# A change to a kernel

A Trainium2 kernel in raw Bass. Each change is traced through the code before it is run; then its result is given, and at the end why.

## The inputs

The reference program's inputs, by name, type and shape:

~~~text
x: float32 [8, 256, 128]
ctx_768: float32 [8, 512, 96]
mask_BxS2_bf1: bool [8, 512]
g_xattn: float32 [4]
g_ffn: float32 [4]
L0_xattn_Wq: float32 [128, 128]
L0_xattn_bq: float32 [128]
L0_xattn_Wk: float32 [96, 128]
L0_xattn_bk: float32 [128]
L0_xattn_Wv: float32 [96, 128]
L0_xattn_bv: float32 [128]
L0_xattn_Wo: float32 [128, 128]
L0_xattn_bo: float32 [128]
L0_ffn_W_exp: float32 [128, 512]
L0_ffn_b_exp: float32 [512]
L0_ffn_up_weights: float32 [9, 256, 2, 2]
L0_ffn_up_bias: float32 [512]
L0_ffn_down_weights: float32 [9, 256, 2, 2]
L0_ffn_W_con: float32 [512, 128]
L0_ffn_b_con: float32 [128]
L0_ffn_down_bias: float32 [128]
L1_xattn_Wq: float32 [128, 1024]
L1_xattn_Wk: float32 [96, 1024]
L1_xattn_Wv: float32 [96, 1024]
L1_xattn_Wo: float32 [1024, 128]
L1_xattn_bo: float32 [128]
L1_xattn_q_down: float32 [128, 32]
L1_xattn_q_up: float32 [32, 1024]
L1_xattn_q_alpha: float32 [1]
L1_xattn_k_down: float32 [96, 32]
L1_xattn_k_up: float32 [32, 1024]
L1_xattn_k_alpha: float32 [1]
L1_xattn_v_down: float32 [96, 32]
L1_xattn_v_up: float32 [32, 1024]
L1_xattn_v_alpha: float32 [1]
L1_xattn_o_down: float32 [1024, 32]
L1_xattn_o_up: float32 [32, 128]
L1_xattn_o_alpha: float32 [1]
L1_xattn_Wk_ipa: float32 [96, 1024]
L1_xattn_Wv_ipa: float32 [96, 1024]
L1_ffn_w_router: float32 [128, 8]
L1_ffn_w_up: float32 [7, 128, 512]
L1_ffn_w_gate: float32 [7, 128, 512]
L1_ffn_w_down: float32 [7, 512, 128]
L1_ffn_ws_up: float32 [128, 512]
L1_ffn_ws_gate: float32 [128, 512]
L1_ffn_ws_down: float32 [512, 128]
L2_xattn_Wq: float32 [128, 1024]
L2_xattn_Wk: float32 [96, 1024]
L2_xattn_Wv: float32 [96, 1024]
L2_xattn_Wo: float32 [1024, 128]
L2_xattn_bo: float32 [128]
L2_ffn_col_emb: float32 [16, 128]
L2_ffn_gate_w1: float32 [128, 64]
L2_ffn_gate_b1: float32 [64]
L2_ffn_gate_w2: float32 [64, 16]
L2_ffn_gate_b2: float32 [16]
L2_ffn_W_cols: float32 [16, 128, 32]
L2_ffn_b_cols: float32 [16, 32]
L2_ffn_proj_w: float32 [512, 128]
L2_ffn_proj_b: float32 [128]
L2_ffn_ln_g: float32 [128]
L2_ffn_ln_b: float32 [128]
L3_xattn_Wq: float32 [128, 128]
L3_xattn_Wk: float32 [96, 128]
L3_xattn_Wv: float32 [96, 128]
L3_xattn_Wo: float32 [128, 128]
L3_ffn_Wr: float32 [128, 8]
L3_ffn_br: float32 [8]
L3_ffn_W_up: float32 [4, 128, 341]
L3_ffn_b_up: float32 [4, 341]
L3_ffn_W_down: float32 [8, 341, 128]
L3_ffn_b_down: float32 [8, 128]
~~~

## The kernel

This version passes the check below. Parts that the changes do not touch are left out, as marked.

~~~python
from contextlib import ExitStack
import numpy as np
import concourse.bass as bass
from concourse import mybir
ALU = mybir.AluOpType
ACT = mybir.ActivationFunctionType
AXX = mybir.AxisListType.X
F32 = mybir.dt.float32
F16 = mybir.dt.float16
BF16 = mybir.dt.bfloat16
U8 = mybir.dt.uint8
U32 = mybir.dt.uint32
I32 = mybir.dt.int32
P = 128
B, SQ, D = 8, 256, 128
SK, DC = 512, 96
QT = SQ // P
KC = SK // P
NT = B * QT
HEADS = 16
# ... lines 21 to 32 left out
    def sb(n, shape, dt=F32):
        return ctx.enter_context(nc.sbuf_tensor(f"{name}_{n}", shape, dt))
    def ps(n, shape, dt=F32):
        return ctx.enter_context(nc.psum_tensor(f"{name}_{n}", shape, dt))
    def sem(n):
        SEMAPHORES.append(nc.alloc_semaphore(f"{name}_{n}"))
        return SEMAPHORES[-1]
# ... lines 40 to 45 left out
LEAD = 10
STEPS = B * HEADS
PROBS = 8
CLIP_ROOM = 75.0
class Narrow:
    def __init__(self, name, clip, bias, mask, out_bias, gate, opening_fill, lead_fill, step_fill):
        self.opening_fill, self.lead_fill, self.step_fill = opening_fill, lead_fill, step_fill
        self.name, self.clip, self.bias, self.mask, self.out_bias, self.gate = name, clip, bias, mask, out_bias, gate
# ... lines 54 to 57 left out
        for key in self.bank_order():
            self.turns[key] = len(self.turns)
    def bank_uses(self, n):
        b, h = divmod(n, HEADS)
        out = []
        if h % 4 == 1 and 0 <= (n + 3) // HG < STEPS // HG:
            out.append(("MT", (n + 3) // HG))
        if 0 <= n and b + 2 < B:
            out += {0: [("XT", b + 2)], 3: [("Q", b + 2)], 12: [("K", b + 2)], 14: [("V", b + 2)]}.get(h, [])
        if 1 <= b <= B:
            out += {6: [("S", b - 1)], 8: [("R", b - 1)], 10: [("OP", b - 1)]}.get(h, [])
        return out
# ... lines 70 to 76 stand in the diff
            out += self.bank_uses(n)
        return out
# ... lines 79 to 85 stand in the diff
    with ExitStack() as ctx:
        sb, ps, sem = alloc(nc, ctx, sh.name)
        wq, wk, wv = sb("wq", [P, D]), sb("wk", [P, D]), sb("wv", [P, D])
        wo = sb("wo", [P, 2, D])
        bq = sb("bq", [P, 1])
        bo = sb("bo", [1, D]) if sh.out_bias else None
        sel = sb("sel", [P, HEADS])
        ctxb = [sb(f"ctxb{i}", [P, SK]) for i in range(2)]
        stats, mv = sb("stats", [P, NT, 6]), sb("mv", [P, NT, 2])
        lnv, rstd = sb("lnv", [P, NT]), sb("rstd", [P, NT])
        xn, xnT = sb("xn", [P, QT, D]), sb("xnT", [P, SQ])
# ... lines 97 to 111 left out
        loaded, preset, stats_ready, rstd_ready = sem("loaded"), sem("preset"), sem("stats_ready"), sem("rstd_ready")
# ... lines 113 to 117 left out
        rows_ready, max_ready = sem("rows_ready"), sem("max_ready")
        parts_step, parts_ready = sem("parts_step"), sem("parts_ready")
# ... lines 120 to 125 stand in the diff
            eng.wait_ge(bank_full, sh.turns[key] + 1)
        def been_read(eng, key):
            eng.wait_ge(bank_free, sh.turns[key] + 1)
# ... lines 129 to 131 left out
        loads = [(wk[0:DC, :], dram["Wk"]), (wv[0:DC, :], dram["Wv"])]
# ... lines 133 to 244 left out
        def _(act):
            def take(key):
                full(act, key)
                name, p = key
                if name == "XT":
                    act.copy(xnT[:, :], bank[:, 0:SQ]).then_inc(bank_free, 1)
                elif name == "Q":
                    if p:
                        act.wait_ge(q_written, 48 * p)
                    act.activation(q_hi[:, :], bank[:, 0:SQ], ACT.Identity, bias=bq[:, 0:1]).then_inc(q_hi_ready, 1)
                elif name == "K":
                    if p:
                        act.wait_ge(k_written, 16 * k_writes * p)
                    act.copy(k_hi[:, :], bank[:, :]).then_inc(k_hi_ready, 1)
                elif name == "V":
                    if p >= 3:
                        act.wait_ge(pv_ready, NG * (p - 2))
                    dst = vst[p % 3][:, :, :, :].rearrange("p c (s i j) w -> p (c s) i j w", s=2, i=2)
                    src = bank[:, :].rearrange("p (c i j d) -> p c i j d", c=2 * KC, i=2, j=HG)
                    act.copy(dst[:, :, 0, :, 0:sh.dh], src[:, :, 0])
                    act.copy(dst[:, :, 1, :, sh.dh:2 * sh.dh], src[:, :, 1]).then_inc(bank_free, 1)
            act.wait_ge(stats_ready, 2)
            act.activation(lnv[:, :], mv[:, :, 1], ACT.Ln, bias=eps[:, 0:1]).then_inc(rstd_ready, 1)
            act.wait_ge(rstd_ready, 1)
            act.activation(rstd[:, :], lnv[:, :], ACT.Exp, scale=-0.5).then_inc(rstd_ready, 1)
# ... lines 270 to 274 left out
            for n in sh.steps():
# ... lines 276 to 287 left out
                                       scale=sh.scale).then_inc(exp_ready, 1)
# ... lines 289 to 294 stand in the diff
                name, p = key
                if sh.turns[key]:
                    pe.wait_ge(bank_free, sh.turns[key])
                if name == "XT":
                    pe.wait_ge(xn_ready, p + 1)
                    for t in range(QT):
# ... lines 301 to 404 left out
        def _(dve):
            def take(key):
                full(dve, key)
                name, p = key
                if name == "Q":
                    dve.wait_ge(q_hi_ready, p + 1)
                    if p:
                        dve.wait_ge(q_written, 48 * p)
                    dve.scalar_tensor_tensor(q_lo[:, :], bank[:, 0:SQ], bq[:, 0:1], q_hi[:, :], ALU.add, ALU.subtract)\
                       .then_inc(bank_free, 1)
                elif name == "K":
                    dve.wait_ge(k_hi_ready, p + 1)
                    if p:
                        dve.wait_ge(k_written, 16 * k_writes * p)
                    dve.tensor_tensor(k_lo[:, :], bank[:, :], k_hi[:, :], ALU.subtract).then_inc(bank_free, 1)
                elif name == "MT":
                    u = p // NG
                    dst = qst[u % 3][:, p % NG, :]
                    dve.tensor_tensor(dst, bank[:, :].bitcast(F16)[:, 0:SQ], dst, ALU.add).then_inc(bank_free, 1)
                elif name == "S":
                    dve.reciprocal(r_sum[:, :], bank[:, 0:4 * HEADS]).then_inc(inverted, 1)
                    dve.wait_ge(inverted, p + 1)
                    dve.tensor_copy(r_rows[:, :, :, :].rearrange("p t s (h d) -> p (t s h) d", d=sh.dh),
                                    r_sum[:, :].unsqueeze(2).broadcast_to([P, 4 * HEADS, sh.dh])).then_inc(bank_free, 1)
                elif name == "R":
                    dve.tensor_tensor(attn[:, :, :], u_sb[:, :, :], bank[:, :].rearrange("p (s q) -> p s q", s=2),
                                      ALU.mult).then_inc(bank_free, 1)
                elif name == "OP":
# ... lines 433 to 438 stand in the diff
            else:
                dve.memset(bq[:, :], 0.0)
# ... lines 441 to 445 left out
            ins.then_inc(stats_ready, 1)
            dve.wait_ge(stats_ready, 1)
            for t in range(NT):
                ins = dve.bn_aggr(mv[:, t, :], stats[:, t, :])
            ins.then_inc(stats_ready, 1)
            dve.wait_ge(loaded, 16 * len(loads))
# ... lines 452 to 454 left out
            for n in sh.steps():
                r = n + LEAD
                if r < STEPS:
                    if r % HG == 0 and r >= 4 * HG:
                        full(dve, ("MT", r // HG - 4))
# ... lines 460 to 473 stand in the diff
R_SCALE = 2048.0
FOLDED = HEADS + 4
class Wide:
    def __init__(self, name, ipa, gate):
        self.name, self.ipa, self.gate = name, ipa, gate
        self.scale = 64 ** -0.5
        self.keys = SK - IPA if ipa else SK
        self.turns, self.hi_turns = {}, {}
        for n in self.steps():
            for key in self.mid_uses(n) + self.end_uses(n):
                self.turns[key] = len(self.turns)
# ... lines 485 to 491 stand in the diff
            out.append(("MT", (n + 1) // 2))
        return out
    def end_uses(self, n):
        out = []
        if n % 2 == 0 and 0 <= n + KEYS_LEAD < LAST_PAIR:
# ... lines 497 to 500 left out
        b, at = divmod(n, PAIRS)
# ... lines 502 to 505 left out
        if self.ipa and at == 1 and 0 <= b - 1 < B:
            out.append(("PT", b - 1))
        if at in (3, 4) and 0 <= b - 1 < B:
            out += [("R", b - 1, 2 * (at - 3)), ("R", b - 1, 2 * (at - 3) + 1)]
        if at == 6 and 0 <= b - 1 < B:
# ... lines 511 to 517 stand in the diff
        sb, ps, sem = alloc(nc, ctx, sh.name)
        wo, bo, tails, sel_sum, sel_r = ready.wo, ready.bo, ready.tails, ready.sel_sum, ready.sel_r
# ... lines 520 to 522 left out
        mv = ready.mv
        lnv, rstd = sb("lnv", [P, NT]), sb("rstd", [P, NT])
        xn = sb("xn", [P, QT, D])
# ... lines 526 to 539 left out
        if ipa:
            sel_w, g_all, g_ipa = ready.sel_w, ready.g_all, sb("g_ipa", [64, B, D])
            xnT = [sb(f"xnT{i}", [P, SQ]) for i in range(2)]
# ... lines 543 to 551 left out
        rstd_ready, xn_ready = sem("rstd_ready"), sem("xn_ready")
        bank_full, bank_free = sem("bank_full"), [sem(f"bank_free{i}") for i in range(3)]
        hi_ready = sem("hi_ready")
        rows_ready, max_ready = [sem(f"rows_ready{i}") for i in range(2)], sem("max_ready")
        parts_step, parts_ready = sem("parts_step"), sem("parts_ready")
# ... lines 557 to 563 stand in the diff
        def been_read(eng, key):
            turn = sh.turns[key]
            eng.wait_ge(bank_free[turn % 3], turn // 3 + 1)
# ... lines 567 to 637 left out
        def _(act):
            def take(key):
                name = key[0]
                if name in ("MT", "R", "OP", "SI"):
                    return
                full(act, key)
                bank, free = bank_of(key)
                if name == "XT":
                    if ipa:
                        act.copy(xnT[key[1] % 2][:, :], bank[:, 0:SQ])
                    act.copy(xnT_hi[:, :], bank[:, 0:SQ]).then_inc(hi_ready, 1)
                elif name == "K":
                    act.activation(k_hi[key[1] % 8][:, :], bank[:, :], ACT.Copy, scale=1.0 / W_SCALE).then_inc(hi_ready, 1)
                elif name == "Q":
                    act.activation(q_hi[key[1] % 4][:, :, :].rearrange("p m q -> p (m q)"), bank[:, :], ACT.Copy,
                                   scale=1.0 / W_SCALE).then_inc(hi_ready, 1)
                elif name == "V":
                    i = key[2]
                    act.activation(vst[key[1] % 3][:, 2 * i:2 * i + 2, :].rearrange("p c n -> p (c n)"), bank[:, :], ACT.Copy,
                                   scale=1.0 / W_SCALE).then_inc(free, 1)
                elif name == "PT":
                    act.copy(pt_ipa[:, :], bank[0:64, 0:SQ]).then_inc(free, 1)
# ... lines 660 to 670 left out
            act.activation(lnv[:, :], mv[:, :, 1], ACT.Ln, bias=eps[:, 0:1]).then_inc(rstd_ready, 1)
            act.wait_ge(rstd_ready, 1)
            act.activation(rstd[:, :], lnv[:, :], ACT.Exp, scale=-0.5).then_inc(rstd_ready, 1)
            for n in sh.steps():
# ... lines 675 to 687 left out
                if at == 1 and 1 <= b <= B:
                    act.wait_ge(sums_ready, b)
                    if b >= 2:
                        act.wait_ge(r_step, b - 1)
                    act.copy(sums[:, :], u_ps[:, 1, :]).then_inc(sums_taken, 1)
                if 0 <= n < LAST_PAIR:
                    exponentials(n, 1)
                if ipa and at == 5 and 0 <= b < B:
                    been_read(act, ("SI", b))
# ... lines 697 to 702 stand in the diff
                name, turn = key[0], sh.turns[key]
                if turn >= 3:
# ... lines 705 to 839 left out
        def _(dve):
            def take(key):
                name = key[0]
                if name in ("V", "PT"):
                    return
                full(dve, key)
                bank, free = bank_of(key)
                if name in ("K", "Q", "XT"):
                    dve.wait_ge(hi_ready, sh.hi_turns[key] + 1)
                if name == "XT":
                    dve.tensor_tensor(xnT_lo[:, :], bank[:, 0:SQ], xnT_hi[:, :], ALU.subtract).then_inc(free, 1)
                elif name == "K":
                    dve.scalar_tensor_tensor(k_lo[key[1] % 8][:, :], bank[:, :], 1.0 / W_SCALE, k_hi[key[1] % 8][:, :],
                                             ALU.mult, ALU.subtract).then_inc(free, 1)
                elif name == "Q":
                    hi, lo = (q[key[1] % 4][:, :, :].rearrange("p m q -> p (m q)") for q in (q_hi, q_lo))
                    dve.scalar_tensor_tensor(lo, bank[:, :], 1.0 / W_SCALE, hi, ALU.mult, ALU.subtract).then_inc(free, 1)
                elif name == "MT":
                    dve.tensor_copy(pt[key[1] % 3][:, :], bank[:, :].bitcast(F16)[:, 0:SQ]).then_inc(free, 1)
                elif name == "R":
                    at = key[1] % 2 * PAIRS + 2 * key[2]
                    u = u_sb[:, at:at + 2, :].rearrange("p m q -> p (m q)")
                    dve.scalar_tensor_tensor(u, u, 1.0 / R_SCALE, bank[:, :], ALU.mult, ALU.mult).then_inc(free, 1)
                elif name == "OP":
                    b = key[1]
                    x = x_res[:, b * QT:(b + 1) * QT, :]
                    dve.scalar_tensor_tensor(x, bank[:, 0:QT * D].rearrange("p (t n) -> p t n", t=QT),
                                             gates[:, sh.gate:sh.gate + 1], x, ALU.mult, ALU.add).then_inc(free, 1)
                elif name == "SI":
                    b = key[1]
                    flat = bank[:, 0:QT * HEADS * IPA].rearrange("p (a t) -> p a t", t=IPA)
                    dve.tensor_reduce(m_ipa[:, :], flat, AXX, ALU.max).then_inc(ipa_step, 1)
                    dve.wait_ge(ipa_step, 4 * b + 1)
                    dve.tensor_tensor(s_ipa[:, :, :], flat, m_ipa[:, :].unsqueeze(2).broadcast_to([P, QT * HEADS, IPA]),
                                      ALU.subtract).then_inc(free, 1)
# ... lines 875 to 882 left out
            def normalise(b):
                if b:
                    full(dve, ("XT", b - 1))
                for t in range(QT):
                    at = b * QT + t
# ... lines 888 to 893 stand in the diff
                dve.wait_ge(r_step, b + 1)
                dve.tensor_scalar(r_hi[:, :], r_sum[:, :], R_SCALE, None, ALU.mult).then_inc(r_ready, 1)
                dve.wait_ge(r_ready, 2 * b + 1)
                dve.scalar_tensor_tensor(r_mix[:, :], r_sum[:, :], ready.low_rows[:, 0:1], r_hi[:, :], ALU.mult, ALU.subtract)\
                   .then_inc(r_ready, 1)
            def row_max(r, t):
# ... lines 900 to 902 left out
                for hh in range(2):
                    dve.wait_ge(rows_ready[hh], 2 * r + t + 1)
# ... lines 905 to 913 left out
            dve.wait_ge(rstd_ready, 2)
            normalise(0)
            for n in sh.steps():
# ... lines 917 to 924 left out
                for key in sh.end_uses(n):
                    take(key)
                if at == 6 and 1 <= b + 2 < B:
                    normalise(b + 2)
                if ipa and at == 6 and 0 <= b < B:
# ... lines 930 to 944 stand in the diff
        xnT_ready = sem("xnT_ready")
        with nc.Block() as block:
            @block.sync
            def _(sp):
                for dst, src in loads:
                    sp.dma_start(dst, src).then_inc(loaded, 16)
                for dst, src, arrived in later:
                    sp.dma_start(dst, src).then_inc(arrived, 16)
                if loads:
# ... lines 954 to 966 stand in the diff
                                            ALU.subtract, ALU.mult)
                    if t % 4 == 3:
# ... lines 969 to 975 stand in the diff
                for k in range(NT // 4):
                    act.wait_ge(turned_ready, k + 1)
                    act.copy(xnT[:, k * 512:(k + 1) * 512], turned[k % 2][:, :, :].rearrange("p t n -> p (t n)"))\
# ... lines 979 to 990 left out
class Butterflies:
# ... lines 992 to 994 left out
        sb, _, sem = alloc(nc, ctx, name)
# ... lines 996 to 1004 left out
    def load(self, act):
        w = self.w
        loads = [(self.w_exp[:, :], w["W_exp"]), (self.w_conT[:, :], w["W_conT"]), (self.b_exp[:, :], w["b_exp"].unsqueeze(0)),
# ... lines 1008 to 1030 left out
        ins = eng.tensor_tensor(v[:, :, second, :], part[2 * second], part[2 * second + 1], ALU.add)
# ... lines 1032 to 1050 left out
        def sb(n, shape, dt=F32):
            return ctx.enter_context(nc.sbuf_tensor(f"{name}_{n}", shape, dt, side="right"))
        _, _, sem = alloc(nc, ctx, name)
        inner = HEADS * 64
        self.wo, self.bo = sb("wo", [P, PAIRS, D]), sb("bo", [1, D])
# ... lines 1056 to 1060 left out
        self.stats, self.mv = sb("stats", [P, NT, 6]), sb("mv", [P, NT, 2])
# ... lines 1062 to 1068 left out
        self.loads = [(self.wk[0:DC, :], dram["Wk"]), (self.wq[:, :], dram["Wq"]), (self.wv[0:DC, :], dram["Wv"]),
                      (self.wo[:, :, :], dram["Wo"].rearrange("(i p) n -> p i n", p=P)),
                      (self.tails[0][:, :], dram["tail"][0]), (self.tails[1][:, :], dram["tail"][1]),
                      (self.low_rows[:, :], dram["low_rows"]), (self.sel_sum[:, :, :], dram["sel_sum"]),
                      (self.sel_r[:, :, :], dram["sel_r"]), (self.bo[:, :], dram["bo"].unsqueeze(0))]
# ... lines 1074 to 1081 left out
class Merge:
    def __init__(self, nc, ctx, name, dram, ready, ident):
        def sb(n, shape, dt=F32):
            return ctx.enter_context(nc.sbuf_tensor(f"{name}_{n}", shape, dt, side="right"))
        _, ps, sem = alloc(nc, ctx, name)
        inner = HEADS * 64
        self.ready, self.ident = ready, ident
# ... lines 1089 to 1098 left out
        for n in "kqvo":
            loads = [(self.wide[self.rows[n], :], dram["o_downT" if n == "o" else f"{n}_up"]),
# ... lines 1101 to 1120 left out
        at = 2 * (k % 2)
# ... lines 1122 to 1153 left out
        at = 0 if second else 2
# ... lines 1155 to 1168 left out
        at = 2 * (k % 2)
# ... lines 1170 to 1195 left out
        at = 0 if second else 2
# ... lines 1197 to 1199 left out
def butterfly_ffn(nc, name, x_res, gates, const, folded, ahead, ahead_dram, dense):
    ident, _, _, _, ones, eps = const
    chunks, hidden = NT // 4, 512
    with ExitStack() as ctx:
        sb, ps, sem = alloc(nc, ctx, name)
        merge = Merge(nc, ctx, name + "w", ahead_dram, ahead, ident)
        stats, mv, lnv, rstd = sb("stats", [P, NT, 6]), sb("mv", [P, NT, 2]), sb("lnv", [P, NT]), sb("rstd", [P, NT])
        xn, x_hi, x_lo = sb("xn", [P, NT, D]), sb("x_hi", [P, NT * P], F16), sb("x_lo", [P, NT * P], F16)
# ... lines 1208 to 1214 left out
        stats_ready, rstd_ready, xn_ready = sem("stats_ready"), sem("rstd_ready"), sem("xn_ready")
# ... lines 1216 to 1218 left out
        next_stats = sem("next_stats")
        with nc.Block() as block:
# ... lines 1221 to 1340 left out
            def _(dve):
# ... lines 1342 to 1350 left out
                def take(k):
                    dve.wait_ge(y_ready, k + 1)
                    dve.wait_ge(shifted, k + 1)
                    x = x_res[:, 4 * k:4 * k + 4, :]
                    dve.scalar_tensor_tensor(x, xy_ps[k % 2][:, :, :], gates[:, 4:5], x, ALU.mult, ALU.add).then_inc(y_taken, 1)
                    dve.wait_ge(y_taken, k + 1)
                    for t in range(4 * k, 4 * k + 4):
                        ins = dve.bn_stats(ahead.stats[:, t, :], x_res[:, t, :])
                    ins.then_inc(next_stats, 1)
                    dve.wait_ge(next_stats, k + 1)
                    for t in range(4 * k, 4 * k + 4):
                        dve.bn_aggr(ahead.mv[:, t, :], ahead.stats[:, t, :])
# ... lines 1363 to 1395 left out
ROUTED, TILES = 7, 22
# ... lines 1397 to 1406 left out
def expert_ffn(nc, name, x_res, gates, const, io, coming, w):
    ident, ones = const[0], const[4]
    hidden = 512
    sh = Routed()
    jobs, steps = sh.jobs, len(sh.jobs)
    with ExitStack() as ctx:
        sb, ps, sem = alloc(nc, ctx, name)
        xn, xnT = sb("xn", [P, NT, D]), sb("xnT", [P, NT * P])
        wu, wg = sb("wu", [P, ROUTED + 1, hidden]), sb("wg", [P, ROUTED + 1, hidden])
        wd = sb("wd", [P, ROUTED + 1, 4, D])
        wu_hi, wu_lo, wg_hi, wg_lo = (sb(n, [P, ROUTED + 1, hidden], F16) for n in ("wu_hi", "wu_lo", "wg_hi", "wg_lo"))
        x_hi, x_lo = sb("x_hi", [P, NT * P], F16), sb("x_lo", [P, NT * P], F16)
        wr, iota, before = sb("wr", [P, 8]), sb("iota", [P, 8]), sb("before", [P, P])
# ... lines 1420 to 1434 stand in the diff
            z, e, eq, at, pos = (sb2(n, [P, NT, 8]) for n in ("z", "e", "eq", "at", "pos"))
# ... lines 1436 to 1458 left out
            summed, next_stats = sem("summed"), sem("next_stats")
            half = TILES // 2
            x_slots, y_slots = io["x_slots"], io["y_slots"]
# ... lines 1462 to 1467 stand in the diff
                    for i in range(2):
# ... lines 1469 to 1475 left out
                def _(pool):
                    for k in range(4):
                        cols = slice(k * 512, (k + 1) * 512)
                        pool.wait_ge(x_hi_ready, k + 1)
                        pool.tensor_tensor(x_lo[:, cols], xnT[:, cols], x_hi[:, cols], ALU.subtract).then_inc(x_lo_ready, 1)
                    pool.wait_ge(io["slots_cleared"], 32)
# ... lines 1482 to 1490 left out
                def _(pe):
# ... lines 1492 to 1544 left out
                    for s in range(steps + 2):
# ... lines 1546 to 1550 left out
                        ahead = sh.routed_at(s + 1)
# ... lines 1552 to 1557 left out
                        ahead = sh.routed_at(s + 2)
# ... lines 1559 to 1565 left out
                def _(act):
                    def split(n):
                        act.activation(wg_hi[:, n, :], wg[:, n, :], ACT.Copy, scale=W_SCALE)
                        act.activation(wu_hi[:, n, :], wu[:, n, :], ACT.Copy, scale=W_SCALE).then_inc(w_hi_ready, 1)
# ... lines 1570 to 1576 left out
                    for s in range(steps + 1):
# ... lines 1578 to 1582 left out
                        ahead = sh.routed_at(s + 2)
# ... lines 1584 to 1601 left out
                def _(dve):
                    def over_experts(a):
                        return a[:, :].unsqueeze(2).broadcast_to([P, NT, 8])
                    def split(n, k):
                        dve.wait_ge(w_hi_ready, k)
                        for src, hi, lo in ((wg, wg_hi, wg_lo), (wu, wu_hi, wu_lo)):
                            ins = dve.scalar_tensor_tensor(lo[:, n, :], src[:, n, :], W_SCALE, hi[:, n, :], ALU.mult, ALU.subtract)
                        ins.then_inc(w_ready, 1)
# ... lines 1610 to 1616 left out
                    def take(s):
                        kind, i = jobs[s]
                        dve.wait_ge(y_ready, s + 1)
                        if kind == "shared":
                            dve.scalar_tensor_tensor(x_res[:, i, :], y_ps, gates[:, 5:6], x_res[:, i, :],
                                                     ALU.mult, ALU.add).then_inc(y_taken, 1)
                        else:
                            dve.tensor_copy(ys[:, i, :], y_ps).then_inc(y_taken, 1)
# ... lines 1625 to 1688 left out
                    for s in range(steps + 2):
                        if 2 <= s < steps:
                            hidden_values(s)
                        ahead = sh.routed_at(s + 2)
# ... lines 1693 to 1706 left out
                    for k in range(4):
# ... lines 1708 to 1714 left out
                        ins.then_inc(next_stats, 1)
                        dve.wait_ge(next_stats, k + 1)
                        for t in range(4 * k, 4 * k + 4):
                            dve.bn_aggr(coming.mv[:, t, :], coming.stats[:, t, :])
def column_ffn(nc, name, x_res, gates, const, io, w, dense):
    ident, _, _, _, ones, eps = const
# ... lines 1721 to 1723 left out
    with ExitStack() as ctx:
        sb, ps, sem = alloc(nc, ctx, name)
        identh = io["identh"]
# ... lines 1727 to 1730 left out
        w1_hi, w1_lo = sb("w1_hi", [P, gate_dim], F16), sb("w1_lo", [P, gate_dim], F16)
        w_cols, b_cols = sb("w_cols", [P, hidden]), sb("b_cols", [P, 4])
# ... lines 1733 to 1739 stand in the diff
        gl, th, lg, z, eq, at, d, tz, num, den = (sb(n, [P, half, cols]) for n in (
# ... lines 1741 to 1748 left out
        hg_ps, mask_ps = ps("hg_ps", [P, TB]), ps("mask_ps", [P, TB])
# ... lines 1750 to 1757 stand in the diff
            sem(n) for n in ("hg_ready", "hg_taken", "routed", "act_route", "choice"))
# ... lines 1759 to 1763 left out
        with nc.Block() as block:
# ... lines 1765 to 1778 left out
            def _(pool):
# ... lines 1780 to 1787 left out
                pool.tensor_scalar(ln_b[:, :], ln_b[:, :], gates[:, 6:7], None, ALU.mult).then_inc(gain_ready, 1)
# ... lines 1789 to 1800 left out
            def _(pe):
# ... lines 1802 to 1826 left out
                def gate(k):
# ... lines 1828 to 1903 left out
            def _(act):
# ... lines 1905 to 1929 left out
                act.wait_ge(early, 16 * 6)
# ... lines 1931 to 1937 stand in the diff
                act.activation(rstd[:, :], lnv[:, :], ACT.Exp, scale=-0.5).then_inc(rstd_ready, 1)
                act.wait_ge(ce_step, 3)
                act.activation(ce_r[:, :], ce_ln[:, :], ACT.Exp, scale=-0.5).then_inc(ce_step, 1)
                act.wait_ge(rows_ready, 2)
                act.activation(norm_r[:, :], ln2[:, :], ACT.Exp, scale=-0.5).then_inc(rows_ready, 1)
# ... lines 1943 to 1973 left out
            def _(dve):
# ... lines 1975 to 2023 left out
                def take(k):
                    dve.wait_ge(y_ready, k + 1)
                    dve.wait_ge(xb_ready, k + 1)
                    dve.wait_ge(weighed, k // 2 + 1)
                    for i in range(4):
                        t = 4 * k + i
                        dve.scalar_tensor_tensor(y[:, t, :], xy_ps[k % 2][:, i, :], p_top[:, t:t + 1], xb[:, t, :], ALU.mult, ALU.add)\
                           .then_inc(y_taken, 1)
                    for i in range(4):
                        t = 4 * k + i
                        dve.wait_ge(y_taken, t + 1)
                        ins = dve.bn_stats(stats2[:, t, :], y[:, t, :])
                    ins.then_inc(y_step, 1)
                    dve.wait_ge(y_step, 2 * k + 1)
                    for i in range(4):
                        t = 4 * k + i
                        ins = dve.bn_aggr(mv2[:, t, :], stats2[:, t, :])
                    ins.then_inc(y_step, 1)
                def centre(k):
                    dve.wait_ge(y_step, 2 * k + 2)
                    dve.wait_ge(gain_ready, 1)
# ... lines 2045 to 2057 stand in the diff
                dve.reduce_sum(ce_n[:, :], ce2[:, :], AXX).then_inc(ce_step, 1)
                dve.wait_ge(rows_ready, 1)
                dve.wait_ge(rstd_ready, 1)
                dve.tensor_tensor(ln2[:, :], ln2[:, :], lnv[:, :], ALU.subtract).then_inc(rows_ready, 1)
                dve.wait_ge(rstd_ready, 2)
                normalise(0)
                dve.wait_ge(ce_step, 4)
                dve.tensor_scalar(ce_r[:, :], ce_r[:, :], 1e12, W_SCALE, ALU.min, ALU.mult).then_inc(ce_step, 1)
                dve.wait_ge(ce_step, 5)
                dve.tensor_scalar(ce_s[:, :], col_emb[:, :], ce_r[:, 0:1], None, ALU.mult).then_inc(ce_step, 1)
                normalise(1)
                dve.wait_ge(rows_ready, 3)
                dve.tensor_scalar(xn_r[:, :], norm_r[:, :], 1e12, 1.0 / W_SCALE, ALU.min, ALU.mult)
                dve.wait_ge(ce_step, 7)
                dve.tensor_copy(ce_hi[:, :], route_ps[1][:, 0, 0, :]).then_inc(ce_ready, 1)
                dve.wait_ge(ce_ready, 1)
                dve.tensor_tensor(ce_lo[:, :], route_ps[1][:, 0, 0, :], ce_hi[:, :], ALU.subtract).then_inc(ce_ready, 2)
# ... lines 2075 to 2093 left out
def choice_ffn(nc, name, x_res, gates, const, io, w):
    ident, _, _, _, ones, _ = const
# ... lines 2096 to 2099 left out
    with ExitStack() as ctx:
        sb, ps, sem = alloc(nc, ctx, name)
        xn, xnT = sb("xn", [P, NT, D]), sb("xnT", [P, NT * P])
        wr, br = sb("wr", [P, experts]), sb("br", [P, experts])
        wu, bu = sb("wu", [P, groups, width]), sb("bu", [P, 3, groups])
        wu_hi, wu_lo = sb("wu_hi", [P, groups, width], F16), sb("wu_lo", [P, groups, width], F16)
        wd, bd = sb("wd", [P, experts, 3, D]), sb("bd", [1, experts, D])
        same, before, masks = sb("same", [P, P]), sb("before", [P, P]), sb("masks", [P, rounds * tries], U32)
# ... lines 2108 to 2114 left out
        loads = [(wr[:, :], w["Wr"], loaded), (br[:, :], w["br"].partition_broadcast(P), loaded), (same[:, :], io["c_same"], loaded),
                 (before[:, :], io["c_before"], loaded), (masks[:, :], io["c_masks"], loaded),
                 (slot_no[:, :], io["c_slot_no"], loaded), (token_no[:, :], io["c_token_no"], loaded),
                 (wu[:, :, :], w["W_up"].rearrange("g p f -> p g f"), wu_loaded), (bd[:, :, :], w["b_down"].unsqueeze(0), wd_loaded)]
        for c, (at, n) in enumerate(spans):
# ... lines 2120 to 2126 stand in the diff
            count_ps, back_ps = ps("count", [P, 4]), ps("back", [P, P])
            top, total, z, e, probs = (sb2(n, s) for n, s in (
# ... lines 2129 to 2143 left out
            with nc.Block() as block:
                @block.sync
                def _(sp):
                    sp.dma_start(io["xn_rows"].rearrange("(t p) d -> p t d", p=P), xn[:, :, :]).then_inc(rows_stored, 16)
                    sp.dma_start(rows.rearrange("(t p) d -> p t d", p=P), x_res[:, :, :]).then_inc(out_stored, 16)
                @block.gpsimd
                def _(pool):
# ... lines 2151 to 2154 left out
                    pool.tensor_scalar(share[:, :, :], probs[:, :, :], gates[:, 7:8], None, ALU.mult).then_inc(share_step, 1)
# ... lines 2156 to 2419 left out
def program(nc, io, layers):
    SEMAPHORES.clear()
    with ExitStack() as ctx:
        sb, ps, sem = alloc(nc, ctx, "top")
        x_res = sb("x_res", [P, NT, D])
        gates = sb("gates", [P, 8])
        gates_in = sb("gates_in", [P, 8])
        ident, bsel, ones = sb("ident", [P, P]), sb("bsel", [P, P]), sb("ones", [P, SK])
        identb, identh = sb("identb", [P, P], BF16), sb("identh", [P, P], F16)
        cvec, eps = sb("cvec", [P, 2]), sb("eps", [P, 1])
        mask_in, mask_f = sb("mask_in", [B, SK], U8), sb("mask_f", [B, SK])
# ... lines 2431 to 2440 stand in the diff
                for dst, src in ((x_res[:, :, :], io["x"].rearrange("b (t p) d -> p (b t) d", p=P)),
                                 (gates_in[:, 0:4], io["g_xattn"].partition_broadcast(P)),
                                 (gates_in[:, 4:8], io["g_ffn"].partition_broadcast(P)),
                                 (ident[:, :], io["c_ident"]), (identh[:, :], io["c_identh"]),
# ... lines 2445 to 2453 left out
                sp.dma_start(mask_rows, mask_h[:, :]).then_inc(stored, 16)
# ... lines 2455 to 2457 left out
                sp.dma_start(rows, zeros[:, :].unsqueeze(1).broadcast_to([P, TILES, D])).then_inc(slots_cleared, 16)
                sp.dma_start(io["y_slots"][TILES * P:TILES * P + 1, :], zeros[0:1, :]).then_inc(slots_cleared, 16)
            @block.scalar
            def _(act):
                act.wait_ge(loaded, 7 * 16)
                act.activation(gates[:, :], gates_in[:, :], ACT.Tanh).then_inc(ready, 1)
# ... lines 2464 to 2474 left out
        const = (ident, identb, cvec, bsel, ones, eps)
        def weights(prefix, names):
            return {n: io[f"{prefix}_{n}"] for n in names}
        def narrow_io(layer):
            return weights(f"{layer}_xattn", "Wq Wk Wv Wo_rows".split()) | {
                "ctxT": io["ctxT"], "sel": io["c_sel"], "k_scr": io[f"scratch_{layer}x_k"],
                "q_scr": io[f"scratch_{layer}x_q"]}
        wide_io = {"ctxT": io["ctxT"], "sel_sum": io["c_sel_sum"], "sel_r": io["c_sel_r"], "low_rows": io["c_low_rows"]}
        wide_names = "Wq Wk Wv Wo bo".split()
        l1_io = wide_io | {"tail": io["c_tail_ipa"], "g_scr": io["scratch_g"]} | weights(
            "L1_xattn", wide_names + "q_downT q_up q_alpha k_downT k_up k_alpha v_downT v_up v_alpha o_downT o_up o_alpha "
                                     "Wk_ipa Wv_ipa".split())
        l2_io = wide_io | {"tail": io["c_tail"]} | weights("L2_xattn", wide_names)
        early = ExitStack()
        with ExitStack() as c2:
            folding = Butterflies(nc, c2, "L0w", weights("L0_ffn", "W_exp b_exp up_weights up_bias down_weights W_conT b_con "
                                                         "down_bias".split()))
# ... lines 2492 to 2504 stand in the diff
            expert_ffn(nc, "L1f", x_res, gates, const, io, ahead,
                       weights("L1_ffn", "w_router w_up w_gate w_down ws_up ws_gate ws_down".split()))
        nc.clear_and_free_semaphores(SEMAPHORES)
# ... lines 2508 to 2514 stand in the diff
                       weights("L2_ffn", "col_emb gate_w1 gate_b1 gate_w2 gate_b2 W_cols b_colsT proj_w proj_b ln_g ln_b".split()), dense)
# ... lines 2516 to 2522 stand in the diff
def constants():
# ... lines 2524 to 2570 left out
def kernel(**inputs):
# ... lines 2572 to 2588 left out
    io = {n: nc.dram_tensor(f"in_{n}", a.shape, mybir.dt.from_np(a.dtype), kind="ExternalInput").ap()
          for n, a in arrays.items()}
    io["scratch_mask"] = nc.dram_tensor("scratch_mask", (B, SK), F16).ap()
    io["x_slots"] = nc.dram_tensor("x_slots", (TILES * P + NT * P, D), F32).ap()
    io["y_slots"] = nc.dram_tensor("y_slots", (TILES * P + 1, D), F32).ap()
    io["xn_rows"] = nc.dram_tensor("xn_rows", (NT * P, D), F32).ap()
    io["scratch_g"] = nc.dram_tensor("scratch_g", (64, B, D), F32).ap()
    for name in ("L0x", "L3x"):
        io[f"scratch_{name}_k"] = nc.dram_tensor(f"scratch_{name}_k", (32 * HEADS, SK), F16).ap()
        io[f"scratch_{name}_q"] = nc.dram_tensor(f"scratch_{name}_q", (32 * HEADS, SQ), F16).ap()
    io["out"] = nc.dram_tensor("out_x", (B, SQ, D), F32, kind="ExternalOutput").ap()
# ... lines 2600 to 2602 left out
~~~

## The check

Each version is built for the chip and then run in the instruction-level simulator with its race detector on. The run must end, and the outputs must be finite and agree with the reference within bounds. A version can fail by a data race, a semaphore race, a deadlock, NaN or inf, wrong values, a read of memory that it has not written, or a refusal by the build. The simulator fills memory that was never written with NaN and refuses most reads of bytes that still belong to an earlier tile.

## Change 1, to the kernel above

~~~diff
--- before.py
+++ after.py
@@ -70,7 +70,7 @@
     def opening(self):
         return [("K", 0), ("XT", 0), ("Q", 0), ("XT", 1), ("V", 0), ("K", 1), ("Q", 1), ("V", 1)]
     def steps(self):
-        return range(-LEAD, STEPS + 11)
+        return range(-LEAD, STEPS + 12)
     def bank_order(self):
         out = self.opening()
         for n in self.steps():
@@ -79,7 +79,7 @@
     def dve_caps(self, n):
         return True
 def narrow_attention(nc, sh, dram, res, const, folding=None):
-    x_res, gates = res
+    x_res, gates, after = res
     ident, identh, ones, eps, dense = const
     clip, mask = sh.clip, sh.mask
     rk = DC + 1 if sh.bias else DC
@@ -120,6 +120,7 @@
         st_ready, exp_ready = sem("st_ready"), sem("exp_ready")
         capped_dve, capped_pool = sem("capped_dve"), sem("capped_pool")
         pv_ready, u_ready, inverted = sem("pv_ready"), sem("u_ready"), sem("inverted")
+        next_stats = sem("next_stats")
         k_scr, q_scr = dram["k_scr"], dram["q_scr"]
         k_writes = 3 + mask
         def full(eng, key):
@@ -289,6 +290,8 @@
                 for key in sh.bank_uses(n):
                     if key[0] in ("XT", "Q", "K", "V"):
                         take(key)
+            if after:
+                act.activation(lnv[0:1, 0:1], ones[0:1, 0:1], ACT.Ln)
         @block.tensor
         def _(pe):
             def use(key):
@@ -433,6 +436,14 @@
                     x = x_res[:, p * QT:(p + 1) * QT, :]
                     dve.scalar_tensor_tensor(x, bank[:, 0:QT * D].rearrange("p (t n) -> p t n", t=QT),
                                              gates[:, sh.gate:sh.gate + 1], x, ALU.mult, ALU.add).then_inc(bank_free, 1)
+            def measure(b):
+                been_read(dve, ("OP", b))
+                for t in range(b * QT, (b + 1) * QT):
+                    ins = dve.bn_stats(after[0][:, t, :], x_res[:, t, :])
+                ins.then_inc(next_stats, 1)
+                dve.wait_ge(next_stats, b + 1)
+                for t in range(b * QT, (b + 1) * QT):
+                    dve.bn_aggr(after[1][:, t, :], after[0][:, t, :])
             if sh.bias:
                 for c in ctxb:
                     dve.memset(c[DC:DC + 1, :], 1.0)
@@ -460,14 +471,16 @@
                     dve.wait_ge(rows_ready, r + 1)
                     dve.tensor_reduce(neg_max[r // HG % 4][:, r % HG, :], row_ps[r % 2][:, :, :], AXX, ALU.max, negate=True)\
                        .then_inc(max_ready, 1)
-                for key in sh.bank_uses(n):
-                    if key[0] in ("Q", "K", "MT", "S", "R", "OP"):
-                        take(key)
                 if clip and 0 <= n < STEPS and sh.dve_caps(n):
                     dve.wait_ge(exp_ready, 2 * n + 2)
                     pr = probs[n % PROBS][:, :, :]
                     dve.tensor_scalar(pr, pr, float(np.exp(np.float32(-CLIP_ROOM))), 1.0, ALU.max, ALU.min)\
                        .then_inc(capped_dve, 1)
+                for key in sh.bank_uses(n):
+                    if key[0] in ("Q", "K", "MT", "S", "R", "OP"):
+                        take(key)
+                if after and n % HEADS == 11 and 1 <= n // HEADS <= B:
+                    measure(n // HEADS - 1)
 PAIRS = HEADS // 2
 ROWS_LEAD, KEYS_LEAD = 4, 6
 LAST_PAIR = B * PAIRS
@@ -485,7 +498,7 @@
                 if key[0] in ("K", "Q", "XT"):
                     self.hi_turns[key] = len(self.hi_turns)
     def steps(self):
-        return range(-8, LAST_PAIR + 7)
+        return range(-8, LAST_PAIR + 8)
     def mid_uses(self, n):
         out = [("K", n + KEYS_LEAD)] if 0 <= n + KEYS_LEAD < LAST_PAIR else []
         if n % 2 and 0 <= n + 1 < LAST_PAIR:
@@ -511,7 +524,7 @@
             out.append(("OP", b - 1))
         return out
 def wide_attention(nc, sh, dram, res, const, ready):
-    x_res, gates = res
+    x_res, gates, after = res
     ident, identh, ones, eps = const
     ipa = sh.ipa
     with ExitStack() as ctx:
@@ -557,7 +570,7 @@
         st_ready, exp_ready = [sem(f"st_ready{i}") for i in range(2)], sem("exp_ready")
         fold_step, folded_ready = sem("fold_step"), sem("folded_ready")
         pv_ready, sums_ready, u_ready, sums_taken = sem("pv_ready"), sem("sums_ready"), sem("u_ready"), sem("sums_taken")
-        r_step, r_ready = sem("r_step"), sem("r_ready")
+        r_step, r_ready, next_stats = sem("r_step"), sem("r_ready"), sem("next_stats")
         ipa_step, ipa_exp = sem("ipa_step"), sem("ipa_exp")
         def full(eng, key):
             eng.wait_ge(bank_full, sh.turns[key] + 1)
@@ -697,6 +710,7 @@
                     act.activation(e_ipa[:, :, :], s_ipa[:, :, :], ACT.Exp, scale=sh.scale).then_inc(ipa_exp, 1)
                 for key in sh.end_uses(n):
                     take(key)
+            act.activation(lnv[0:1, 0:1], ones[0:1, 0:1], ACT.Ln)
         @block.tensor
         def _(pe):
             def use(key):
@@ -888,6 +902,14 @@
                     ins = dve.tensor_scalar(xn[:, t, :], x_res[:, at, :], mv[:, at, 0:1], rstd[:, at:at + 1],
                                             ALU.subtract, ALU.mult)
                 ins.then_inc(xn_ready, 1)
+            def measure(b):
+                been_read(dve, ("OP", b))
+                for t in range(b * QT, (b + 1) * QT):
+                    ins = dve.bn_stats(after[0][:, t, :], x_res[:, t, :])
+                ins.then_inc(next_stats, 1)
+                dve.wait_ge(next_stats, b + 1)
+                for t in range(b * QT, (b + 1) * QT):
+                    dve.bn_aggr(after[1][:, t, :], after[0][:, t, :])
             def invert(b):
                 dve.wait_ge(sums_taken, b + 1)
                 dve.reciprocal(r_sum[:, :], sums[:, :]).then_inc(r_step, 1)
@@ -930,15 +952,15 @@
                     small_softmax(b)
                 if at == 1 and 1 <= b <= B:
                     invert(b - 1)
-def layernorm_all(nc, name, x_res, xn, xnT, const, loads, later=()):
+                if at == 7 and 1 <= b <= B:
+                    measure(b - 1)
+def layernorm_all(nc, name, x_res, xn, xnT, const, mv, loads, later=()):
     ident, _, _, _, _, eps = const
     with ExitStack() as ctx:
         sb, ps, sem = alloc(nc, ctx, name + "n")
-        stats, mv = sb("stats", [P, NT, 6]), sb("mv", [P, NT, 2])
         lnv, rstd = sb("lnv", [P, NT]), sb("rstd", [P, NT])
         turned = [ps(f"turned{i}", [P, 4, P]) for i in range(2)]
         loaded = sem("loaded")
-        stats_ready = sem("stats_ready")
         rstd_ready = sem("rstd_ready")
         xn_ready = sem("xn_ready")
         turned_ready = sem("turned_ready")
@@ -954,13 +976,6 @@
                     sp.wait_ge(loaded, 16 * len(loads))
             @block.vector
             def _(dve):
-                for t in range(NT):
-                    ins = dve.bn_stats(stats[:, t, :], x_res[:, t, :])
-                ins.then_inc(stats_ready, 1)
-                dve.wait_ge(stats_ready, 1)
-                for t in range(NT):
-                    ins = dve.bn_aggr(mv[:, t, :], stats[:, t, :])
-                ins.then_inc(stats_ready, 1)
                 dve.wait_ge(rstd_ready, 2)
                 for t in range(NT):
                     ins = dve.tensor_scalar(xn[:, t, :], x_res[:, t, :], mv[:, t, 0:1], rstd[:, t:t + 1],
@@ -969,7 +984,6 @@
                         ins.then_inc(xn_ready, 1)
             @block.scalar
             def _(act):
-                act.wait_ge(stats_ready, 2)
                 act.activation(lnv[:, :], mv[:, :, 1], ACT.Ln, bias=eps[:, 0:1]).then_inc(rstd_ready, 1)
                 act.wait_ge(rstd_ready, 1)
                 act.activation(rstd[:, :], lnv[:, :], ACT.Exp, scale=-0.5).then_inc(rstd_ready, 1)
@@ -1420,15 +1434,14 @@
         seg, marks, tile_no = sb("seg", [P, 8, NT]), sb("marks", [P, NT]), sb("tile_no", [P, TILES])
         router_loaded, shared_loaded, up_loaded, down_loaded = (
             sem(n) for n in ("router_loaded", "shared_loaded", "up_loaded", "down_loaded"))
-        layernorm_all(nc, name, x_res, xn, xnT, const, [], [
+        layernorm_all(nc, name, x_res, xn, xnT, const, io["mv"], [], [
             (wr[:, :], w["w_router"], router_loaded), (iota[:, :], io["c_iota8"], router_loaded),
             (before[:, :], io["c_earlier"], router_loaded), (seg[:, :, :], io["c_seg"], router_loaded),
             (marks[:, :], io["c_marks"], router_loaded), (tile_no[:, :], io["c_tile_no"], router_loaded),
             (wg[:, ROUTED, :], w["ws_gate"], shared_loaded), (wu[:, ROUTED, :], w["ws_up"], shared_loaded),
             (wd[:, ROUTED, :, :], w["ws_down"].rearrange("(c p) n -> p c n", p=P), shared_loaded),
             (wg[:, 0:ROUTED, :], w["w_gate"].rearrange("e p n -> p e n"), up_loaded),
-            (wu[:, 0:ROUTED, :], w["w_up"].rearrange("e p n -> p e n"), up_loaded)]
-            + [(wd[:, e, :, :], w["w_down"][e].rearrange("(c p) n -> p c n", p=P), down_loaded) for e in range(ROUTED)])
+            (wu[:, 0:ROUTED, :], w["w_up"].rearrange("e p n -> p e n"), up_loaded)])
         with ExitStack() as c2:
             sb2, ps, sem = alloc(nc, c2, name + "r")
             top, p_top, first, slot_f, w_tok = (sb2(n, [P, NT]) for n in ("top", "p_top", "first", "slot_f", "w_tok"))
@@ -1462,6 +1475,8 @@
             with nc.Block() as block:
                 @block.sync
                 def _(sp):
+                    for e in range(ROUTED):
+                        sp.dma_start(wd[:, e, :, :], w["w_down"][e].rearrange("(c p) n -> p c n", p=P)).then_inc(down_loaded, 16)
                     for dst, src in coming.loads:
                         sp.dma_start(dst, src).then_inc(coming.loaded, 16)
                     sp.wait_ge(put, 16 * NT)
@@ -1733,7 +1748,7 @@
         w_hi, w_lo, expand = sb("w_hi", [P, hidden], F16), sb("w_lo", [P, hidden], F16), sb("expand", [cols, 4, P], F16)
         proj_w, proj_b = sb("proj_w", [P, 4, D]), sb("proj_b", [P, D])
         ln_g, ln_b, iota = sb("ln_g", [P, D]), sb("ln_b", [P, D]), sb("iota", [P, cols])
-        stats, mv, lnv, rstd = sb("stats", [P, NT, 6]), sb("mv", [P, NT, 2]), sb("lnv", [P, NT]), sb("rstd", [P, NT])
+        mv, lnv, rstd = io["mv"], sb("lnv", [P, NT]), sb("rstd", [P, NT])
         ln2, norm_r, xn_r = sb("ln2", [P, NT]), sb("norm_r", [P, NT]), sb("xn_r", [P, NT])
         xn, x_hi, x_lo = sb("xn", [P, NT, D]), sb("x_hi", [P, NT * P], F16), sb("x_lo", [P, NT * P], F16)
         hg = [sb(f"hg{i}", [gate_dim, TB]) for i in range(2)]
@@ -1750,8 +1765,8 @@
         route_ps = [ps(f"route{i}", [P, 2, half, cols]) for i in range(2)]
         up_ps = [ps(f"up{i}", [P, TB]) for i in range(2)]
         early, late = sem("early"), sem("late")
-        ce_step, ce_ready, stats_ready, rstd_ready, rows_ready = (
-            sem(n) for n in ("ce_step", "ce_ready", "stats_ready", "rstd_ready", "rows_ready"))
+        ce_step, ce_ready, rstd_ready, rows_ready = (
+            sem(n) for n in ("ce_step", "ce_ready", "rstd_ready", "rows_ready"))
         w_step, w1_ready, w_ready = sem("w_step"), sem("w1_ready"), sem("w_ready")
         xn_ready, turned, hi_ready, lo_ready = sem("xn_ready"), sem("turned"), sem("hi_ready"), sem("lo_ready")
         hg_ready, hg_taken, routed, act_route, choice = (
@@ -1931,7 +1946,6 @@
                 act.activation(w1_hi[:, :], w1[:, :], ACT.Copy, scale=W_SCALE).then_inc(w_step, 1)
                 act.wait_ge(ce_step, 2)
                 act.activation(ce_ln[:, :], ce_n[:, :], ACT.Ln).then_inc(ce_step, 1)
-                act.wait_ge(stats_ready, 2)
                 act.activation(lnv[:, :], mv[:, :, 1], ACT.Ln, bias=eps[:, 0:1]).then_inc(rstd_ready, 1)
                 act.activation(ln2[:, :], mv[:, :, 1], ACT.Ln, scale=float(D)).then_inc(rows_ready, 1)
                 act.wait_ge(rstd_ready, 1)
@@ -2045,13 +2059,6 @@
                     for t in range(4 * k, 4 * k + 4):
                         ins = dve.scalar_tensor_tensor(u[:, t, :], y[:, t, :], mv2[:, t, 0:1], ln_g[:, :], ALU.subtract, ALU.mult)
                     ins.then_inc(centred, 1)
-                for t in range(NT):
-                    ins = dve.bn_stats(stats[:, t, :], x_res[:, t, :])
-                ins.then_inc(stats_ready, 1)
-                dve.wait_ge(stats_ready, 1)
-                for t in range(NT):
-                    ins = dve.bn_aggr(mv[:, t, :], stats[:, t, :])
-                ins.then_inc(stats_ready, 1)
                 dve.wait_ge(early, 16 * 6)
                 dve.tensor_tensor(ce2[:, :], col_emb[:, :], col_emb[:, :], ALU.mult).then_inc(ce_step, 1)
                 dve.wait_ge(ce_step, 1)
@@ -2120,7 +2127,7 @@
             loads.append((bu[0:n, c, :], w["b_upT"][at:at + n, :], wd_loaded))
             loads.append((wd[0:n, :, c, :], w["W_down"][:, at:at + n, :].rearrange("e f n -> f e n"), wd_loaded))
         rows = io["out"].rearrange("b s d -> (b s) d")
-        layernorm_all(nc, name, x_res, xn, xnT, const, [], loads)
+        layernorm_all(nc, name, x_res, xn, xnT, const, io["mv"], [], loads)
         with ExitStack() as c2:
             sb2, ps, sem = alloc(nc, c2, name + "r")
             logits, turned = ps("logits", [P, NT, experts]), ps("turned", [P, P])
@@ -2431,10 +2438,11 @@
         mask_h = sb("mask_h", [B, SK], F16)
         dense = sb("dense", [P, SK], F16)
         zeros = sb("zeros", [P, D])
+        after = sb("stats", [P, NT, 6]), sb("mv", [P, NT, 2])
         loaded, ready, stored = sem("loaded"), sem("ready"), sem("stored")
         mask_rows = io["scratch_mask"]
         zeroed, slots_cleared = sem("zeroed"), sem("slots_cleared")
-        io = io | {"slots_cleared": slots_cleared}
+        io = io | {"slots_cleared": slots_cleared, "mv": after[1]}
         with nc.Block() as block:
             @block.sync
             def _(sp):
@@ -2492,13 +2500,13 @@
             if 0 in layers:
                 narrow_attention(nc, Narrow("L0x", clip=True, bias=True, mask=False, out_bias=True, gate=0,
                                              opening_fill=(24, 6), lead_fill=2, step_fill=2),
-                                 narrow_io("L0") | weights("L0_xattn", "bq bk bv bo".split()), (x_res, gates),
+                                 narrow_io("L0") | weights("L0_xattn", "bq bk bv bo".split()), (x_res, gates, None),
                                  (ident, identh, ones, eps, dense), folding)
             if 1 in layers:
                 ahead = WideWeights(nc, early, "L1w", l1_io, True)
                 butterfly_ffn(nc, "L0f", x_res, gates, const, folding, ahead, l1_io, dense)
         if 2 in layers:
-            wide_attention(nc, Wide("L1x", ipa=True, gate=1), l1_io, (x_res, gates), (ident, identh, ones, eps), ahead)
+            wide_attention(nc, Wide("L1x", ipa=True, gate=1), l1_io, (x_res, gates, after), (ident, identh, ones, eps), ahead)
         early.close()
         if 3 in layers:
             ahead = WideWeights(nc, early, "L2w", l2_io, False)
@@ -2508,7 +2516,7 @@
         SEMAPHORES.clear()
         nc.all_engine_barrier()
         if 4 in layers:
-            wide_attention(nc, Wide("L2x", ipa=False, gate=2), l2_io, (x_res, gates), (ident, identh, ones, eps), ahead)
+            wide_attention(nc, Wide("L2x", ipa=False, gate=2), l2_io, (x_res, gates, after), (ident, identh, ones, eps), ahead)
         early.close()
         if 5 in layers:
             column_ffn(nc, "L2f", x_res, gates, const, io | {"identh": identh},
@@ -2516,7 +2524,7 @@
         if 6 in layers:
             narrow_attention(nc, Narrow("L3x", clip=False, bias=False, mask=True, out_bias=False, gate=3,
                                          opening_fill=(24, 6), lead_fill=3, step_fill=1),
-                             narrow_io("L3") | {"mask_rows": mask_rows}, (x_res, gates), (ident, identh, ones, eps, dense))
+                             narrow_io("L3") | {"mask_rows": mask_rows}, (x_res, gates, after), (ident, identh, ones, eps, dense))
         if 7 in layers:
             choice_ffn(nc, "L3f", x_res, gates, const, io,
                        weights("L3_ffn", "Wr br W_up b_upT W_down b_down".split()))
~~~

### Trace

1. The hunks in order.
 - Narrow `steps()` gains one trip, ending at n = 139.
 - `res` gains `after`; new semaphore `next_stats`.
 - ACT gets a closing one-element Ln into `lnv`.
 - DVE gets `measure(b)`. The clip cap moves ahead of the bank takes, and `measure` is called at n % 16 == 11.
 - Wide gets one more trip (to n = 71), `next_stats`, a closing Ln, `measure`, and a call at `at == 7`.
 - `layernorm_all` takes `mv` and loses its own statistics and `stats_ready`.
 - In the expert layer the seven `wd` loads move from the layernorm block to the main block.
 - Column and choice layers read `io["mv"]`; column loses its statistics.
 - `program` allocates `after` = stats [128,16,6] and mv [128,16,2], and passes None or `after`.

2. Narrow trips. LEAD is 10 and STEPS is 128, so n runs -10..139. At n = 27, b = 1 and h = 11, giving `measure(0)`. At n = 75, b = 4 gives `measure(3)`. At n = 139, b = 8 gives `measure(7)`. `("OP", b - 1)` stands at h = 10, so n = 26, 74 and 138: each one trip earlier. Does the added n = 139 create a bank use? h = 11 is not 1 mod 4 and is in neither table, so `turns` does not change. On DVE, r = 149 fails `r < STEPS`, and the cap fails `0 <= n < STEPS`. The bodies of the other engines' loops are left out.

3. Does `measure` read x_res too early? `been_read(dve, ("OP", b))` waits for `bank_free` at turn+1. The OP take writes x_res and carries that increment. Can a different increment meet the wait? PE's `use` waits for `bank_free` to equal the number of earlier turns before filling, and each turn gives one increment, so turn+1 means this very OP has completed. The DVE read-after-write, which the Trainium skill says the drain does not protect, has its semaphore here.

4. Inside `measure`: two `bn_stats` write tiles 2b and 2b+1 of `after[0]`. The last increments `next_stats`, then `wait_ge(next_stats, b + 1)` holds the two `bn_aggr`. Calls come in order b = 0..7, so the values are 1..8. The first of the pair has no increment of its own, but it precedes the second on the Vector queue, which the skill describes as strict FIFO, and a drain lies between. Tiles covered: 8 × 2 = 16 = NT, so every entry of mv is written.

5. The moved cap. Could DVE now wait for ever on `exp_ready >= 2n + 2` before taking bank n? Printed steps place at most one key per trip: XT 0, Q 3, S 6, R 8, OP 10, K 12, V 14, MT 1/5/9/13. A PE `use` in trip n therefore needs the bank takes of earlier trips only, and the moved cap adds to such a take only the exponentials of that earlier trip. For Q and K, DVE already waited on `q_hi_ready` or `k_hi_ready`, which ACT raises after its exponentials of the trip.

6. MT is the one take that writes straight into `qst`, which feeds the scores. It stands at n = 4p - 3 for group p, whose first exponential is at 4p; the cap at 4p - 3 belongs to group p - 1. For p = 5, the take at trip 17 now waits for exp 17, a head of group 4, taken at trip 13. No cycle appears in what is printed. PE's score order is left out, so the slack of three trips cannot be measured exactly. Only L0x has `clip=True`, so only that layer feels the move.

7. Closing Ln on ACT: `ones[0:1, 0:1]` is set long before, and ln 1 = 0. It overwrites lnv[0,0]. Was the earlier reader done? The Exp reading lnv raises `rstd_ready` to 2; in wide, DVE waits for that before `normalise(0)`, then raises `xn_ready`, and the transposes and ACT's `full` follow from it. Narrow's chain runs through `xn_ready` too, with its normalise left out. `ones` is unpacked from `const` in both functions, and both operands are SBUF elements on partition 0.

8. Wide trips: PAIRS = 8, LAST_PAIR = 64, n to 71. OP sits at `at == 6`: n = 14 for b - 1 = 0, n = 70 for 7. `measure` follows at n = 15 and n = 71. At n = 71, `mid_uses` gives nothing (77 and 72 are not below 64); the printed `end_uses` branches ask for other values of `at`. `been_read` waits on `bank_free[turn % 3]` at `turn // 3 + 1`, one increment per turn of that bank, raised by the OP take itself. At n = 15, `normalise` does not run; its call at `at == 6` reads other tiles of x_res.

9. Removed statistics. In `layernorm_all` the removed waits are `stats_ready` 1 on DVE and 2 on ACT. ACT now reads `mv[:, :, 1]` at once. The writer is the previous block's final `bn_aggr` on DVE, with no increment. What orders them? They lie in different `nc.Block()`s; the exit code of a block is not printed. The unchanged `take` of `butterfly_ffn` ends with `dve.bn_aggr(ahead.mv...)` without an increment for wide to read, so the design rests on the block boundary for the same hand-over, though hidden lines in wide's ACT prologue could add a wait. For the column layer, the `bn_aggr` of L2x meets the same boundary.

10. Who writes mv for each reader? Expert (L1f) follows L1x with `after`; column (L2f) follows L2x; choice (L3f) follows L3x. Each attention is the last printed writer of x_res before its feed-forward. `io["mv"]` is in `io` before all three calls, and column receives `io | {...}`. L0x passes None, and `if after` guards its Ln and measure. Rewriting stats in a later layer comes blocks after its last reader.

11. Column counts: `rows_ready` still goes 1 (ACT Ln), 2 (DVE subtract), 3 (ACT Exp); `rstd_ready` 1 and 2; `ce_step` is untouched. DVE starts with `wait_ge(early, 16 * 6)`, as before. No printed user of `stats` or `stats_ready` remains there.

12. Moved `wd` loads: seven DMAs, 16 each, on `down_loaded`, same total, same slices. `wd` belongs to the outer stack and outlives both blocks. The sync queue issues them before `coming.loads` and before `wait_ge(put, ...)`, so they wait on nothing. The consumers' waits are left out; neither their counts nor the increments change.

13. Space and semaphores. `after` costs 384 + 128 = 512 bytes per partition throughout; column gives 512 back, `layernorm_all` only its temporary 512. The total cannot be formed. Semaphores before the mid-program clear: +1 L0x, +1 L1x, -1 L1f; after it: +1, -1, +1, -1. The names carry layer prefixes, so none collides.

14. Weighing: every new read of x_res, `after` and `mv` has a printed writer, and every new wait a reachable, unique increment. The riskiest access is ACT's immediate read of `mv` across blocks, closed by the block boundary that the `ahead.mv` hand-over also uses. Next are the cap move (deadlock, hidden PE order) and 512 bytes of space. A pass is the forecast.

Verdict before the run: it passes the check (chance of passing: 84 in 100).

### Result

The version passed the check. It also gave the right result on a Trainium2 chip.

## Why change 1 passed

A near version read memory that it had not written, or went out of bounds:

~~~text
RuntimeError: Attempt to read data for sbuf tensor L2f_mv (id: 386) accessed memory that's potentially conflicting with
  - L2x_k_hi1 (line 34, 
~~~

From that version to this one:

~~~diff
--- before.py
+++ after.py
@@ -1749,5 +1749,5 @@
         proj_w, proj_b = sb("proj_w", [P, 4, D]), sb("proj_b", [P, D])
         ln_g, ln_b, iota = sb("ln_g", [P, D]), sb("ln_b", [P, D]), sb("iota", [P, cols])
-        stats, mv, lnv, rstd = sb("stats", [P, NT, 6]), sb("mv", [P, NT, 2]), sb("lnv", [P, NT]), sb("rstd", [P, NT])
+        mv, lnv, rstd = io["mv"], sb("lnv", [P, NT]), sb("rstd", [P, NT])
         ln2, norm_r, xn_r = sb("ln2", [P, NT]), sb("norm_r", [P, NT]), sb("xn_r", [P, NT])
         xn, x_hi, x_lo = sb("xn", [P, NT, D]), sb("x_hi", [P, NT * P], F16), sb("x_lo", [P, NT * P], F16)
~~~

The change deletes the column layer's own `bn_stats` and `bn_aggr`, so its `mv` must be the buffer that the preceding attention fills. `measure` in `wide_attention` writes `after[1]`, and `program` puts the same tile into `io` with `"mv": after[1]`. The line `mv, lnv, rstd = io["mv"], sb("lnv", [P, NT]), sb("rstd", [P, NT])` makes the column layer read that tile, allocated at the top and live throughout.

The near version kept `sb("mv", [P, NT, 2])` there. That made a fresh `L2f_mv` which nothing writes any more. It fell on bytes freed by the previous layer, and the first read, likely `act.activation(lnv[:, :], mv[:, :, 1], ACT.Ln, bias=eps[:, 0:1])`, was refused: the message names `L2f_mv` against `L2x_k_hi1`. The rule, from the check's text and this message, is that most reads of bytes still holding an earlier tile's data are refused.

Every reader has its writer: L1x, L2x and L3x receive `after`, ahead of the expert, column and choice layers. The removed `stats_ready` waits on ACT are covered likely by the boundary between two `nc.Block()`s, whose code is not printed; the passing run fits that.

The trace in hindsight. The forecast was right. Step 10 decided it: it paired each reader of `io["mv"]` with the attention before it, which is the link the near version lacked for the column layer. Step 14 ranked the cross-block ordering as riskiest, while the near version broke on which tile is read.

Step 13 holds in its numbers: `lnv` and `rstd` stay in `layernorm_all`, the removed `stats` and `mv` are 384 + 128 = 512 bytes, and "+1, -1, +1, -1" is right for the semaphores after the clear. In step 11, "as before" holds for the wait on `early` itself but not for its place: the removed statistics stood ahead of it on DVE.

Steps 5, 6, 7, 9 and 13 rested partly on left-out lines: PE's score order, narrow's `normalise`, block exit code, the space total. The pass settles these for the simulator; the chip run gave right results.

To carry over. When a layer's own computation of a statistic is removed in favour of one made by an earlier layer, check that every reader's name is bound to the very tile the earlier layer writes, not to a fresh allocation of the same name.
